# A change to a kernel

A Trainium2 kernel in raw Bass for eight cores. Each change is traced through the code before it is run; then its result is given, and at the end why.

## The inputs

From the reference program:

~~~python
kernel_name = 'mk_seq_preln_d1_jaxref_2048_dafc48'
def setup_inputs(seed: int = 0):
    np.random.seed(seed)
    _w = jnp.asarray
    def _L0_attn_setup():
        import jax, jax.numpy as jnp
        import numpy as np
        B, S, H = (8, 1024, 2048)
        NH, DK, DV = (16, 128, 128)
        EPS = 1e-05
        def _rms_norm(x, w):
            norm = jax.lax.rsqrt(jnp.mean(x * x, axis=-1, keepdims=True) + EPS)
            return x * norm * w
        key = jax.random.key(seed)
        ks = jax.random.split(key, 5)
        sc = 0.02
        return {'x': jax.random.normal(ks[0], (B, S, H), dtype=jnp.float32), 'Wq': jax.random.normal(ks[1], (H, NH * DK), dtype=jnp.float32) * sc, 'Wf': jax.random.normal(ks[2], (H, NH * DK), dtype=jnp.float32) * sc, 'Wi': jax.random.normal(ks[3], (H, H), dtype=jnp.float32) * sc, 'Wo': jax.random.normal(ks[4], (H, H), dtype=jnp.float32) * sc, 'g_weight': jnp.ones((H,), dtype=jnp.float32)}
    _L0_attn_in = _L0_attn_setup()
    def _L0_ffn_setup():
        import jax, jax.numpy as jnp
        import numpy as np
        B, S, D, FF, E = (4, 2048, 2048, 8192, 2)
        key = jax.random.key(seed)
        k0, k1, k2, k3, k4 = jax.random.split(key, 5)
        s = 0.02
        return {'hidden_states': jax.random.normal(k0, (B, S, D), jnp.float32), 'gate_w': jax.random.normal(k1, (E, D), jnp.float32) * s, 'w_gate': jax.random.normal(k2, (E, FF, D), jnp.float32) * s, 'w_up': jax.random.normal(k3, (E, FF, D), jnp.float32) * s, 'w_down': jax.random.normal(k4, (E, D, FF), jnp.float32) * s}
    _L0_ffn_in = _L0_ffn_setup()
    _d = {
        "L0_attn_x": _L0_attn_in["x"],
        "L0_attn_Wq": _L0_attn_in["Wq"],
        "L0_attn_Wf": _L0_attn_in["Wf"],
        "L0_attn_Wi": _L0_attn_in["Wi"],
        "L0_attn_Wo": _L0_attn_in["Wo"],
        "L0_attn_g_weight": _L0_attn_in["g_weight"],
        "L0_ffn_gate_w": _L0_ffn_in["gate_w"],
        "L0_ffn_w_gate": _L0_ffn_in["w_gate"],
        "L0_ffn_w_up": _L0_ffn_in["w_up"],
        "L0_ffn_w_down": _L0_ffn_in["w_down"],
    }
    _x0 = _d["L0_attn_x"]
    _d["L0_attn_x"] = jax.random.normal(jax.random.fold_in(jax.random.key(seed), 1), (8, 2048, 2048), dtype=_x0.dtype)
    del _x0
    return _d
~~~

## The kernel

This version passes the check below. Parts that the changes do not touch are left out, as marked.

~~~python
import math
import numpy as np
from contextlib import ExitStack
import concourse.bass as bass
import concourse.mybir as mybir
from concourse.bass_utils import run_bass_kernel_spmd
F32 = mybir.dt.float32
BF16 = mybir.dt.bfloat16
I32 = mybir.dt.int32
AF = mybir.ActivationFunctionType
ALU = mybir.AluOpType
H = 2048
NK = 16
NH = 16
DK = 128
FF = 8192
NF = FF // 128
NE = 2
EPS = 1e-5
# ... lines 20 to 32 stand in the diff
        if name == set_name:
            eng.add_instruction(mybir.InstLoadActFuncSet(
                name=nc.get_next_instruction_name(), act_func_set_id=idx, ins=[], outs=[]))
            return
    raise ValueError(set_name)
def build_program(T=2048, scratch_kind="Internal"):
    CH = T // 128
    NSL = T // 512
    assert T == 2048
    nc = bass.Bass("TRN2", target_bir_lowering=False)
    def dram(name, shape, dt=F32, kind="ExternalInput"):
        return nc.dram_tensor(name, shape, dt, kind=kind).ap()
# ... lines 45 to 53 left out
    crt = dram("crt", [128, 64])
    ctab = dram("ctab", [128, (NU + len(TILES)) * NU])
    tinit = dram("tinit", [2 * CAP, 2])
    czero = dram("czero", [128, H])
    gwt = dram("gwt", [128, NH])
    cones = dram("cones", [128, 128])
    cident = dram("cident", [128, 128])
    ctri = dram("ctri", [128, 256])
    cbias = dram("cbias", [128, 8])
    q_s = dram("q_s", [T // 128, 128, H], BF16, kind=scratch_kind)
    g_s = dram("g_s", [T // 128, 128, H], F32, kind=scratch_kind)
    k_s = dram("k_s", [T // 128, 128, H], BF16, kind=scratch_kind)
    v_s = dram("v_s", [T // 128, 128, H], BF16, kind=scratch_kind)
    o_s = dram("o_s", [NH, 128, T], BF16, kind=scratch_kind)
    x1_d = dram("x1_d", [4 * (T + 128), 512], F32, kind=scratch_kind)
    xln_d = dram("xln_d", [T + 128, H], BF16, kind=scratch_kind)
    tab_d = dram("tab_d", [2 * CAP, 2], F32, kind=scratch_kind)
    out_s = dram("out_s", [4 * (T + 128), 512], F32, kind="ExternalOutput")
    TOP = ExitStack()
    with TOP:
        E = TOP.enter_context
        def sem(name):
            return E(nc.semaphore(name))
        onesb = E(nc.sbuf_tensor("onesb", [128, 128], BF16))
        onesf = E(nc.sbuf_tensor("onesf", [128, 128], F32))
        identb = E(nc.sbuf_tensor("identb", [128, 128], BF16))
        trif = E(nc.sbuf_tensor("trif", [128, 256], BF16))
# ... lines 81 to 83 left out
        crts = E(nc.sbuf_tensor("crts", [128, 64], F32))
        idxu = E(nc.sbuf_tensor("idxu", [128, NU], I32))
# ... lines 86 to 90 left out
        def barrier():
            with nc.Block() as blk:
                tgt = bar_n[0] + 5
                def mk(e):
                    e.drain()
# ... lines 96 to 105 left out
        s_c2 = sem("s_c2")
        s_pcg = sem("s_pcg")
# ... lines 108 to 119 left out
        with ExitStack() as ph01:
# ... lines 121 to 125 left out
            with ExitStack() as ph:
                Ep = ph.enter_context
                xsq = [Ep(nc.sbuf_tensor(f"xsq{i}", [128, T], BF16)) for i in range(2)]
                t0a = Ep(nc.sbuf_tensor("t0a", [128, T], F32))
                t0b = Ep(nc.sbuf_tensor("t0b", [128, T], F32))
                ssum = [Ep(nc.psum_tensor(f"ssum{i}", [128, 512], F32)) for i in range(NSL)]
                ssq = [Ep(nc.psum_tensor(f"ssq{i}", [128, 512], F32)) for i in range(NSL)]
                blk = Ep(nc.Block())
                @blk.gpsimd
                def _(g):
                    g.dma_start(out=onesb[:], in_=cones).then_inc(s_cst, 16)
                    g.dma_start(out=identb[:], in_=cident).then_inc(s_cst, 16)
                    g.dma_start(out=trif[:], in_=ctri).then_inc(s_cst, 16)
                    for k in range(NK):
                        g.dma_start(out=xb[:, k * T:(k + 1) * T], in_=x_fm[k]).then_inc(s_x0, 16)
                    for k in range(NK):
                        g.dma_start(out=wbuf[0][:, k * 1024:(k + 1) * 1024],
                                    in_=wq[k][:, 0:1024]).then_inc(s_wh[0], 16)
                    g.dma_start(out=xln_d[T:T + 128, :], in_=czero).then_inc(s_pcg, 16)
                @blk.sync
                def _(sy):
                    sy.dma_start(out=onesf[:], in_=cones).then_inc(s_cpl, 16)
                    sy.dma_start(out=gwtile[:], in_=gwt).then_inc(s_cpl, 16)
                    sy.dma_start(out=cbt[:], in_=cbias).then_inc(s_cpl, 16)
                    sy.dma_start(out=tokw[:], in_=ctokw).then_inc(s_c2, 16)
                    sy.dma_start(out=crts[:], in_=crt).then_inc(s_c2, 16)
                    sy.dma_start(out=tab_d, in_=tinit).then_inc(s_c2, 16)
                    for c in range(4):
                        sy.dma_start(out=x1_d[4 * T + 128 * c:4 * T + 128 * (c + 1), :],
                                     in_=czero[:, c * 512:(c + 1) * 512]).then_inc(s_c2, 16)
                @blk.scalar
                def _(s_):
                    _preload_set(nc, s_, "natural_log_exp_and_others")
                    s_.wait_ge(s_x0, 16 * NK)
                    for k in range(NK):
                        if k >= 2:
# ... lines 162 to 164 left out
                    for ns in range(NSL):
# ... lines 166 to 168 left out
                        s_.drain()
                        s_.activation(rrep[:, sl], t0a[:, sl], AF.Exp, scale=-0.5).then_inc(s_r0, 1)
                @blk.tensor
                def _(t):
                    t.wait_ge(s_cst, 48)
                    t.wait_ge(s_x0, 16 * NK)
                    for k in range(NK):
                        t.wait_ge(s_sq, k + 1)
                        for ns in range(NSL):
# ... lines 178 to 180 left out
                            mm = t.matmul(ssq[ns][:], onesb[:], xsq[k % 2][:, sl],
                                          start=(k == 0), stop=(k == NK - 1))
                        mm.then_inc(s_mst, 1)
                @blk.vector
                def _(v):
                    for ns in range(NSL):
                        v.wait_ge(s_mst, NK)
                        sl = slice(ns * 512, (ns + 1) * 512)
                        v.tensor_scalar(mrep[:, sl], ssum[ns][:], 1.0 / H, None, ALU.mult)
                        v.drain()
                        v.tensor_tensor(t0a[:, sl], mrep[:, sl], mrep[:, sl], ALU.mult)
                        v.drain()
                        v.scalar_tensor_tensor(t0b[:, sl], ssq[ns][:], 1.0 / H, t0a[:, sl],
                                               ALU.mult, ALU.subtract).then_inc(s_v0, 1)
            NT = T // 512
            with ExitStack() as ph:
# ... lines 197 to 204 left out
                pp = [Ep(nc.psum_tensor(f"pp{i}", [128, 512], F32)) for i in range(6)]
# ... lines 206 to 235 left out
                def _(v):
                    v.wait_ge(s_r0, NSL)
                    for k in range(NK):
                        xk = xb[:, k * T:(k + 1) * T]
                        v.tensor_tensor(t1a[:], xk, mrep[:], ALU.subtract)
                        v.drain()
                        v.tensor_tensor(xk, t1a[:], rrep[:], ALU.mult).then_inc(s_ln1, 1)
                        v.drain()
                    nf = 0
                    for gi, (mat, hidx, dd, nt) in enumerate(groups):
# ... lines 246 to 250 left out
                        v.drain()
                        v.scalar_tensor_tensor(stf[gi % 3][:], e_td[:], 0.5, e_tc[gi % 3][:],
                                               ALU.mult, ALU.subtract).then_inc(s_ev2, 1)
                        v.drain()
# ... lines 255 to 268 left out
                def _(t):
                    for gi, (mat, hidx, dd, nt) in enumerate(groups):
                        if gi == 2:
                            t.wait_ge(s_ln1, NK)
                        if gi == 0 or groups[gi - 1][1] != hidx:
                            t.wait_ge(s_wh[hidx % 2], 16 * NK * (hidx // 2 + 1))
# ... lines 275 to 277 left out
                        if mat < 2:
                            dlo = (dd % 8) * 128
                            for k in range(NK):
                                if gi < 2:
                                    t.wait_ge(s_ln1, k + 1)
                                mm = t.matmul(pp[gi % 6][:],
# ... lines 284 to 286 left out
                        else:
                            for k in range(NK):
                                mm = t.matmul(pp[gi % 6][:],
# ... lines 290 to 292 left out
                        mm.then_inc(s_mmP, 1)
# ... lines 294 to 303 left out
                def _(s_):
                    s_.preload_act_table(AF.Silu)
                    for gi, (mat, hidx, dd, nt) in enumerate(groups):
# ... lines 307 to 311 left out
                        if mat == 0:
                            s_.activation(stq[gi % 3][:], pp[gi % 6][:], AF.Silu).then_inc(s_evP, 1)
                        elif mat == 1:
                            s_.activation(e_ta[gi % 3][:], pp[gi % 6][:], AF.Abs)
                            s_.drain()
                            s_.activation(e_tb[gi % 3][:], e_ta[gi % 3][:], AF.Exp, scale=-1.0)
                            s_.drain()
# ... lines 319 to 322 left out
                            s_.drain()
# ... lines 324 to 369 left out
        with ExitStack() as ph:
# ... lines 371 to 437 left out
            def _(s_):
                _preload_set(nc, s_, "natural_log_exp_and_others")
                for ci in range(CH):
# ... lines 441 to 446 left out
                    s_.drain()
                    s_.activation(e1t[:], AA[ci % 2][:], AF.Exp, scale=1.0, bias=bcol(2))
                    s_.drain()
# ... lines 450 to 470 left out
            def _(v):
# ... lines 472 to 474 left out
                v.drain()
                v.engine_nop().then_inc(s_pz, 1)
                for ci in range(CH):
# ... lines 478 to 485 left out
                    v.drain()
# ... lines 487 to 496 left out
                    v.tensor_tensor(qe[:], qsl[:, cc * H:(cc + 1) * H],
                                    e1t[:], ALU.mult).then_inc(s_ke, 1)
                    for pr in range(NH // 2):
                        v.wait_ge(s_s1, 8 * ci + pr + 1)
                        v.tensor_tensor(ssb[:, pr * 256:(pr + 1) * 256], sp[pr % 2][:], trif[:],
                                        ALU.mult).then_inc(s_m1, 1)
# ... lines 503 to 506 left out
                    for hd in range(NH):
                        v.wait_ge(s_s4, 8 * ci + hd // 2 + 1)
                        v.scalar_tensor_tensor(hsl(hst, hd), hsl(hst, hd), ecC[:, hd:hd + 1],
                                               hp[(hd // 2) % 2][:, (hd % 2) * 128:(hd % 2 + 1) * 128],
                                               ALU.mult, ALU.add).then_inc(s_h4, 1)
# ... lines 512 to 584 left out
        with ExitStack() as ph:
# ... lines 586 to 589 left out
            osq = Ep(nc.sbuf_tensor("osq", [128, NH * 512], BF16))
# ... lines 591 to 608 left out
            selb = Ep(nc.sbuf_tensor("selb", [128, CH], BF16))
            cntb = Ep(nc.sbuf_tensor("cntb", [128, CH + 1], BF16))
# ... lines 611 to 617 left out
            oneh = Ep(nc.sbuf_tensor("oneh", [128, NU], F32))
            utab = Ep(nc.sbuf_tensor("utab", [128, NU + len(TILES)], F32))
            pw = [Ep(nc.psum_tensor(f"pw{i}", [128, 512], F32)) for i in range(6)]
            pst = Ep(nc.psum_tensor("pst", [128, CH], F32))
            prk = Ep(nc.psum_tensor("prk", [128, CH + 1], F32))
            blk = Ep(nc.Block())
            @blk.gpsimd
            def _(g):
                for k in range(NK):
                    g.dma_start(out=wob[:, k * H:(k + 1) * H], in_=wo[k]).then_inc(s_wo, 16)
                g.wait_ge(s_c2, 16 * 7)
                for i in range(CH):
                    g.wait_ge(s_pos, i + 1)
                    g.indirect_dma_start(
                        out=tab_d, out_offset=bass.IndirectOffsetOnAxis(ap=posi[:, i:i + 1], axis=0),
                        in_=tokw[:, 2 * i:2 * i + 2], in_offset=None).then_inc(s_tab, 16)
                g.wait_ge(s_tab, 16 * CH)
# ... lines 635 to 671 left out
            def _(s_):
# ... lines 673 to 686 left out
                for i in range(CH):
                    if i % 4 == 0:
                        s_.wait_ge(s_ssq, i // 4 + 1)
                        s_.activation(lnr[:, i:i + 4], pst[:, i:i + 4], AF.Ln, scale=1.0 / H, bias=bcol(0))
                        s_.drain()
# ... lines 692 to 694 left out
                    s_.drain()
# ... lines 696 to 706 left out
            def _(v):
                def rank_to_row(i):
                    v.wait_ge(s_rk, i + 1)
                    v.tensor_tensor(pa[:, i:i + 1], crts[:, i:i + 1], prk[:, i:i + 1], ALU.subtract)
                    v.drain()
                    v.scalar_tensor_tensor(pb[:, i:i + 1], prk[:, i:i + 1], -1.0, pa[:, i:i + 1],
                                           ALU.add, ALU.subtract)
                    v.drain()
                    v.scalar_tensor_tensor(posi[:, i:i + 1], pb[:, i:i + 1], self_[:, i:i + 1],
                                           pa[:, i:i + 1], ALU.mult, ALU.add).then_inc(s_pos, 1)
                v.wait_ge(s_gd, 48)
                v.tensor_tensor(gdt[:], gdt[:], xt[2][:], ALU.subtract)
                v.memset(cntb[:, 0:1], 0.0)
                v.drain()
                v.tensor_reduce(gsum[:], gdt[:], mybir.AxisListType.X, ALU.add)
                v.wait_ge(s_c2, 16 * 7)
                for i in range(CH):
                    x1 = xt[i % 3]
                    c = slice(i, i + 1)
                    v.wait_ge(s_r3, i // 4 + 1)
                    v.wait_ge(s_xt[i % 3], 16 * (i // 3 + 1))
                    for db in range(4):
                        v.wait_ge(s_mm3, 4 * i + db + 1)
                        xs_ = x1[:, db * 512:(db + 1) * 512]
                        v.scalar_tensor_tensor(xs_, pw[(4 * i + db) % 6][:], r3t[:, c], xs_,
                                               ALU.mult, ALU.add).then_inc(s_ev3, 1)
                    v.drain()
                    for db in range(4):
                        v.bn_stats(st6[i % 2][:, db * 6:(db + 1) * 6], x1[:, db * 512:(db + 1) * 512])
                    v.drain()
# ... lines 737 to 739 left out
                    v.drain()
# ... lines 741 to 743 left out
                    v.scalar_tensor_tensor(nbt[:, c], mv[i % 2][:, 0:1], -1.0, rlt[:, c],
                                           ALU.mult, ALU.mult).then_inc(s_nb, 1)
                    v.drain()
                    v.tensor_tensor(ndc[:, c], t1c[:, c], rlt[:, c], ALU.mult)
                    v.drain()
                    v.scalar_tensor_tensor(abc_[:, c], ndc[:, c], -1.0, ndc[:, c],
                                           ALU.mult, ALU.max).then_inc(s_nd, 1)
                    v.tensor_single_scalar(self_[:, c], ndc[:, c], 0.0, ALU.is_le)
                    v.tensor_single_scalar(selb[:, c], ndc[:, c], 0.0, ALU.is_le)
                    v.drain()
                    v.tensor_tensor(cntb[:, i + 1:i + 2], cntb[:, c], selb[:, c],
                                    ALU.add).then_inc(s_sel, 1)
# ... lines 756 to 759 left out
                    v.drain()
                    v.reciprocal(tokw[:, 2 * i + 1:2 * i + 2], exc[:, c])
                    v.drain()
# ... lines 763 to 765 left out
                v.drain()
                v.tensor_scalar(thr[:], crts[:, 16:16 + CH], n0t[:, 0:1], None, ALU.is_lt)
                v.drain()
                v.tensor_reduce(p0t[:], thr[:], mybir.AxisListType.X, ALU.add)
                v.drain()
                v.tensor_scalar(oneh[:], crts[:, 32:32 + NU], p0t[:, 0:1], None, ALU.is_equal)
                v.drain()
                ct3 = ctabs[:].rearrange("p (c j) -> p c j", j=NU)
                for c in range(NU + len(TILES)):
                    v.tensor_tensor(ct3[:, c, :], ct3[:, c, :], oneh[:], ALU.mult)
# ... lines 776 to 784 stand in the diff
                def rank(i):
                    t.wait_ge(s_sel, i + 1)
                    if i >= 1:
                        t.wait_ge(s_pos, i)
                    mm = t.matmul(prk[:, i:i + 1], trif[:, 0:128], selb[:, i:i + 1],
                                  start=True, stop=(i == 0))
                    if i >= 1:
                        mm = t.matmul(prk[:, i:i + 1], onesb[:], cntb[:, i:i + 1],
                                      start=False, stop=True)
                    mm.then_inc(s_rk, 1)
                t.wait_ge(s_wo, 16 * NK)
                for i in range(CH):
                    s = i // 4
                    tc = (i % 4) * 128
                    if i % 4 == 0:
# ... lines 800 to 802 left out
                        for j in range(4):
                            for hd in range(NH):
                                c0 = hd * 512 + j * 128
                                mm = t.matmul(pst[:, i + j:i + j + 1], osq[:, c0:c0 + 128],
                                              onesb[:, 0:1], start=(hd == 0), stop=(hd == NH - 1))
                        mm.then_inc(s_ssq, 1)
                    for db in range(4):
# ... lines 810 to 812 left out
                        for k in range(NK):
                            mm = t.matmul(pw[gd % 6][:],
# ... lines 815 to 817 left out
                        mm.then_inc(s_mm3, 1)
# ... lines 819 to 825 left out
        s_tg = [sem("s_tg0"), sem("s_tg1")]
        s_idx = sem("s_idx")
# ... lines 828 to 830 left out
        s_ws = [sem(f"s_ws{i}") for i in range(NSLOT)]
        s_mg = sem("s_mg")
        s_mu = sem("s_mu")
        s_sil = sem("s_sil")
# ... lines 835 to 850 stand in the diff
                        out.append((f, tl, off, w, q == 0, q == len(subs[TILES[tl]]) - 1))
                        off += w
            return out
# ... lines 854 to 919 stand in the diff
                    u = gunits[gi][j]
                    if q >= 2:
                        g.wait_ge(s_tp, 2 * (q - 1))
                    g.indirect_dma_start(
                        out=xg[q % 2][:], out_offset=None, in_=xln_d,
# ... lines 925 to 931 stand in the diff
                    g.indirect_dma_start(
# ... lines 933 to 960 stand in the diff
                gather_weights(1)
# ... lines 962 to 1000 stand in the diff
                n_tp = [0]
                def fill_xs(j):
                    for hf in range(2):
                        s_.wait_ge(s_tp, n_tp[0] + 1)
                        n_tp[0] += 1
                        dst = xs[:].rearrange("p (k t) -> p k t", k=NK)[
                            :, hf * 8:(hf + 1) * 8, j * 128:(j + 1) * 128]
                        s_.copy(dst, tpv[hf].rearrange("p (k t) -> p k t", k=8)).then_inc(s_xs, 1)
                for j in range(n_a):
# ... lines 1010 to 1060 stand in the diff
                    for hf in range(2):
                        if q >= 1:
                            t.wait_ge(s_xs, 2 * q + hf - 1)
                        for k in range(8):
                            kk = hf * 8 + k
                            mm = t.transpose(tpv[hf][:, k * 128:(k + 1) * 128],
                                             xg[q % 2][:, kk * 128:(kk + 1) * 128], identb[:])
                        mm.then_inc(s_tp, 1)
# ... lines 1069 to 1123 stand in the diff
            e = 0 if bits >> i & 1 else 1
            tab[p0, NU + i] = e
            for _ in range(size):
                tab[p0, u] = nxt[e]
# ... lines 1128 to 1130 left out
def _layout_inputs(L0_attn_x, L0_attn_Wq, L0_attn_Wf, L0_attn_Wi, L0_attn_Wo,
# ... lines 1132 to 1140 left out
    wall[:, :NF, :, :H] = w_gate.reshape(NE, NF, 128, NK, 128).transpose(0, 1, 4, 3, 2).reshape(
        NE, NF, 128, H)
    wall[:, :NF, :, H:] = w_up.reshape(NE, NF, 128, NK, 128).transpose(0, 1, 4, 3, 2).reshape(
        NE, NF, 128, H)
    wall[:, NF:] = w_down.reshape(NE, 4, 512, 8, 8, 128).transpose(0, 1, 3, 5, 4, 2).reshape(
        NE, 32, 128, 2 * H)
    tok = np.arange(T, dtype=np.float32).reshape(T // 128, 128).T
    ctokw = np.zeros((128, T // 128, 2), np.float32)
    ctokw[:, :, 0] = tok
    crt = np.zeros((128, 64), np.float32)
# ... lines 1151 to 1157 stand in the diff
        "wq": kslab(L0_attn_Wq),
        "wf": kslab(L0_attn_Wf),
        "wi": kslab(L0_attn_Wi),
        "wo": kslab(L0_attn_Wo),
        "wall": wall,
        "grep": np.ascontiguousarray(np.broadcast_to(gate_w.reshape(NE, 1, H), (NE, 128, H))),
        "ctokw": ctokw.reshape(128, -1),
        "crt": crt,
        "ctab": np.ascontiguousarray(np.broadcast_to(_unit_table().T.reshape(1, -1), (128, (NU + len(TILES)) * NU))),
        "tinit": tinit,
        "czero": np.zeros((128, H), np.float32),
# ... lines 1169 to 1171 left out
        "ctri": np.tile(np.triu(np.ones((128, 128), np.float32)), (1, 2)),
        "cbias": np.tile(np.array([EPS, 1.0, SH + LNC, -SH, SH, 0.0, 0.0, 0.0],
# ... lines 1174 to 1180 left out
        in_maps.append(dict(shared, x_fm=xf, x_tm=xb))
# ... lines 1182 to 1185 left out
    T = L0_attn_x.shape[1]
# ... lines 1187 to 1195 left out
    return np.stack(outs, axis=0)
~~~

## The check

Each version is built for the chip and then run in the instruction-level simulator with its race detector on. The run must end, and the outputs must be finite and agree with the reference within bounds. A version can fail by a data race, a semaphore race, a deadlock, NaN or inf, wrong values, a read of memory that it has not written, or a refusal by the build. The simulator fills memory that was never written with NaN and refuses most reads of bytes that still belong to an earlier tile.

## Change 1, to the kernel above

~~~diff
--- before.py
+++ after.py
@@ -20,13 +20,14 @@
 SH = 50.0
 LNC = math.log(1.0 / math.sqrt(DK))
 ACL = -135.0
-TILES = (6, 5, 3, 2, 1)
-GROUPS = ((0,), (1, 4), (2, 3))
+TILES = (8, 2, 4, 4)
+GROUPS = ((2, 3), (0, 1))
 NU = sum(TILES)
 CAP = NU * 128
 NBLK = 96
-NSLOT = 7
-NSEG = 6
+NSLOT = 6
+FC = 8
+NCH = NF // FC
 def _preload_set(nc, eng, set_name):
     from concourse.hw_specs import get_activation_tables
     for idx, name in enumerate(get_activation_tables(nc.m.arch).keys()):
@@ -776,9 +777,9 @@
                 v.drain()
                 v.tensor_reduce(utab[:], ct3, mybir.AxisListType.X, ALU.add)
                 v.drain()
-                v.tensor_scalar(idxu[:], utab[:, 0:NU], crts[:, 49:50], None, ALU.add)
+                v.tensor_scalar(idxu[:], utab[:, 0:NU], crts[:, 60:61], None, ALU.add)
                 v.tensor_scalar(idxw[:], utab[:, NU:NU + len(TILES)], float(NBLK * 128),
-                                crts[:, 49:50], ALU.mult, ALU.add)
+                                crts[:, 60:61], ALU.mult, ALU.add)
                 v.drain()
             @blk.tensor
             def _(t):
@@ -835,16 +836,17 @@
         s_hm = sem("s_hm")
         s_my = sem("s_my")
         s_ye = sem("s_ye")
-        s_sg = [sem(f"s_sg{i}") for i in range(NSEG)]
-        s_sc = [sem(f"s_sc{i}") for i in range(NSEG)]
         ubase = [sum(TILES[:i]) for i in range(len(TILES))]
-        subs = {6: (3, 3), 5: (3, 2), 3: (3,), 2: (2,), 1: (1,)}
+        subs = {8: (4, 4), 7: (4, 3), 6: (3, 3), 5: (3, 2), 4: (4,), 3: (3,), 2: (2,), 1: (1,)}
         gunits = [[ubase[tl] + j for tl in grp for j in range(TILES[tl])] for grp in GROUPS]
         usl = max(len(g) for g in gunits)
         n_a = len(gunits[0])
+        s_yg = [sem(f"s_yg{j}") for j in range(usl)]
+        s_sc = [sem(f"s_sc{j}") for j in range(usl)]
+        ulead = [sum(len(gunits[j]) for j in range(gi)) for gi in range(len(GROUPS) + 1)]
         def gate_steps(gi):
             out = []
-            for f in range(NF):
+            for f in range(FC):
                 off = 0
                 for tl in GROUPS[gi]:
                     for q, w in enumerate(subs[TILES[tl]]):
@@ -854,66 +856,58 @@
         def down_steps(gi):
             out = []
             for db in range(4):
-                for cb in range(8):
-                    off = 0
-                    for tl in GROUPS[gi]:
-                        out.append((db, cb, tl, off, TILES[tl]))
-                        off += TILES[tl]
+                off = 0
+                for tl in GROUPS[gi]:
+                    out.append((db, tl, off, TILES[tl]))
+                    off += TILES[tl]
             return out
         gsteps = [gate_steps(gi) for gi in range(len(GROUPS))]
         dsteps = [down_steps(gi) for gi in range(len(GROUPS))]
-        gbase = [sum(len(gsteps[j]) for j in range(gi)) for gi in range(len(GROUPS) + 1)]
-        ybase = [sum(32 * len(gunits[j]) for j in range(gi)) for gi in range(len(GROUPS) + 1)]
-        ebase = [sum(4 * len(gunits[j]) for j in range(gi)) for gi in range(len(GROUPS) + 1)]
-        ulead = [sum(len(gunits[j]) for j in range(gi)) for gi in range(len(GROUPS) + 1)]
         stream = []
         freed = []
+        n = 0
+        y = 0
         for gi in range(len(GROUPS)):
-            n = gbase[gi]
-            for (f, tl, off, w, first, last) in gsteps[gi]:
-                n += 1
-                if first:
-                    stream.append((gi, 0, tl, f))
-                if last:
-                    freed.append((0, n))
-            n = ybase[gi]
-            for (db, cb, tl, off, size) in dsteps[gi]:
-                n += size
-                stream.append((gi, 1, tl, NF + db * 8 + cb))
-                freed.append((1, n))
+            for ch in range(NCH):
+                for (f, tl, off, w, first, last) in gsteps[gi]:
+                    n += 1
+                    if first:
+                        stream.append((gi, ch, 0, tl, ch * FC + f))
+                    if last:
+                        freed.append((0, n))
+                for (db, tl, off, size) in dsteps[gi]:
+                    y += size
+                    stream.append((gi, ch, 1, tl, NF + db * 8 + ch))
+                    freed.append((1, y))
         tp_at = {}
         for gi in range(1, len(GROUPS)):
             n_st = len(dsteps[gi - 1])
             for j in range(len(gunits[gi])):
-                tp_at[(gi - 1, 3 + (j * (n_st - 8)) // len(gunits[gi]))] = (gi, j)
+                tp_at.setdefault((gi - 1, (j * n_st) // len(gunits[gi])), []).append((gi, j))
         with ExitStack() as ph:
             Ep = ph.enter_context
             xs = Ep(nc.sbuf_tensor("xs", [128, NK * usl * 128], BF16))
-            hb = Ep(nc.sbuf_tensor("hb", [128, NF * usl * 128], BF16))
+            hb = Ep(nc.sbuf_tensor("hb", [128, FC * usl * 128], BF16))
+            yac = [Ep(nc.sbuf_tensor(f"yac{i}", [128, H], F32)) for i in range(usl)]
             wsl = [Ep(nc.sbuf_tensor(f"wsl{i}", [128, 2 * H], BF16)) for i in range(NSLOT)]
-            seg = [Ep(nc.sbuf_tensor(f"seg{i}", [128, 512], F32)) for i in range(NSEG)]
             xg = [Ep(nc.sbuf_tensor(f"xg{i}", [128, H], BF16)) for i in range(2)]
-            tmp4 = [Ep(nc.sbuf_tensor(f"tmp4{i}", [128, 384], BF16)) for i in range(2)]
+            tmp4 = [Ep(nc.sbuf_tensor(f"tmp4{i}", [128, 512], BF16)) for i in range(2)]
             tabu = Ep(nc.sbuf_tensor("tabu", [128, 2 * NU], F32))
             idxt = Ep(nc.sbuf_tensor("idxt", [128, NU], I32))
             idx4 = Ep(nc.sbuf_tensor("idx4", [128, NU], I32))
-            ps = [Ep(nc.psum_tensor(f"ps{i}", [128, 512], F32)) for i in range(2, 8)]
-            pst_ = [Ep(nc.psum_tensor(f"pstb{i}", [128, 512], F32)) for i in range(2)]
+            pg = [Ep(nc.psum_tensor(f"pg{i}", [128, 512], F32)) for i in range(2)]
+            pu = [Ep(nc.psum_tensor(f"pu{i}", [128, 512], F32)) for i in range(2)]
+            py = [Ep(nc.psum_tensor(f"py{i}", [128, 512], F32)) for i in range(4)]
             blk = Ep(nc.Block())
-            tpv = [pst_[i][:].bitcast(BF16) for i in range(2)]
-            def seg_ops(gi):
-                return [(gi, db, j) for db in range(4) for j in range(len(gunits[gi]))]
-            segs = [x for gi in range(len(GROUPS)) for x in seg_ops(gi)]
+            tpv = [pg[i][:].bitcast(BF16) for i in range(2)]
             @blk.gpsimd
             def _(g):
                 n_xg = [0]
-                n_sg = [0]
-                n_sc = [0]
                 def table_rows(u):
                     g.indirect_dma_start(
                         out=tabu[:, 2 * u:2 * u + 2], out_offset=None, in_=tab_d,
                         in_offset=bass.IndirectOffsetOnAxis(ap=idxu[:, u:u + 1], axis=0)
-                    ).then_inc(s_tg[0 if u < n_a else 1], 16)
+                    ).then_inc(s_tg[0 if u in gunits[0] else 1], 16)
                 def gather_rows(gi, j):
                     q = n_xg[0]
                     n_xg[0] += 1
@@ -925,7 +919,7 @@
                         in_offset=bass.IndirectOffsetOnAxis(ap=idxt[:, u:u + 1], axis=0)
                     ).then_inc(s_xg[q % 2], 16)
                 def gather_weights(n):
-                    gi, kind, tl, blkno = stream[n]
+                    gi, ch, kind, tl, blkno = stream[n]
                     if n >= NSLOT:
                         k2, c2 = freed[n - NSLOT]
                         g.wait_ge(s_mu if k2 == 0 else s_my, c2)
@@ -933,28 +927,25 @@
                         out=wsl[n % NSLOT][:], out_offset=None, in_=wall.rearrange("e b p c -> (e b p) c"),
                         in_offset=bass.IndirectOffsetOnAxis(ap=idxw[:, tl:tl + 1], axis=0),
                         element_offset=blkno * 128 * 2 * H).then_inc(s_ws[n % NSLOT], 16)
-                def gather_seg(gi, db):
-                    for j in range(len(gunits[gi])):
-                        q = n_sg[0]
-                        n_sg[0] += 1
-                        u = gunits[gi][j]
-                        if q >= NSEG:
-                            g.wait_ge(s_sc[q % NSEG], 16 * (q // NSEG))
-                        g.indirect_dma_start(
-                            out=seg[q % NSEG][:], out_offset=None, in_=x1_d,
-                            in_offset=bass.IndirectOffsetOnAxis(ap=idx4[:, u:u + 1], axis=0),
-                            element_offset=db * 512).then_inc(s_sg[q % NSEG], 16)
-                def scatter_seg(gi, db):
-                    for j in range(len(gunits[gi])):
-                        q = n_sc[0]
-                        n_sc[0] += 1
-                        u = gunits[gi][j]
-                        g.wait_ge(s_ye, q + 1)
-                        g.indirect_dma_start(
-                            out=out_s, out_offset=bass.IndirectOffsetOnAxis(ap=idx4[:, u:u + 1], axis=0),
-                            in_=seg[q % NSEG][:], in_offset=None,
-                            element_offset=db * 512).then_inc(s_sc[q % NSEG], 16)
-                for u in range(n_a):
+                def gather_y(gi, j):
+                    u = gunits[gi][j]
+                    held = sum(j < len(gg) for gg in gunits[:gi])
+                    if held >= 1:
+                        g.wait_ge(s_sc[j], 64 * held)
+                    g.indirect_dma_start(
+                        out=yac[j][:], out_offset=None,
+                        in_=x1_d.rearrange("(t c) d -> t (c d)", c=4),
+                        in_offset=bass.IndirectOffsetOnAxis(ap=idxt[:, u:u + 1], axis=0)
+                    ).then_inc(s_yg[j], 16)
+                def scatter_y(gi, db, j):
+                    u = gunits[gi][j]
+                    nu = len(gunits[gi])
+                    g.wait_ge(s_ye, 4 * NCH * ulead[gi] + (NCH - 1) * 4 * nu + db * nu + j + 1)
+                    g.indirect_dma_start(
+                        out=out_s, out_offset=bass.IndirectOffsetOnAxis(ap=idx4[:, u:u + 1], axis=0),
+                        in_=yac[j][:, db * 512:(db + 1) * 512], in_offset=None,
+                        element_offset=db * 512).then_inc(s_sc[j], 16)
+                for u in gunits[0]:
                     table_rows(u)
                 g.wait_ge(s_pcg, 16)
                 gather_weights(0)
@@ -962,39 +953,47 @@
                 g.wait_ge(s_idx, 1)
                 for j in range(n_a):
                     gather_rows(0, j)
-                for u in range(n_a, NU):
-                    table_rows(u)
+                for u in range(NU):
+                    if u not in gunits[0]:
+                        table_rows(u)
                 for n in range(2, NSLOT):
                     gather_weights(n)
-                n = 0
-                pend = None
+                nb = NSLOT
                 for gi in range(len(GROUPS)):
-                    ng = NF * len(GROUPS[gi])
-                    for loc in range(ng):
-                        if n >= NSLOT:
-                            gather_weights(n)
-                        n += 1
-                        if loc == 8 and pend is not None:
-                            scatter_seg(*pend)
-                            pend = None
-                    per = 8 * len(GROUPS[gi])
-                    if gi == 0:
-                        g.wait_ge(s_idx, 2)
-                    for loc in range(len(dsteps[gi])):
-                        if n >= NSLOT:
-                            gather_weights(n)
-                        n += 1
-                        db = loc // per
-                        if loc % per == min(per - 1, 8):
-                            if pend is not None:
-                                scatter_seg(*pend)
-                            gather_seg(gi, db)
-                            pend = (gi, db)
-                        if (gi, loc) in tp_at:
-                            gather_rows(*tp_at[(gi, loc)])
-                scatter_seg(*pend)
-                for q in range(NSEG):
-                    g.wait_ge(s_sc[q], 16 * len(range(q, len(segs), NSEG)))
+                    nu = len(gunits[gi])
+                    ng = FC * len(GROUPS[gi])
+                    nd = len(dsteps[gi])
+                    for ch in range(NCH):
+                        for loc in range(ng + nd):
+                            if nb < len(stream):
+                                gather_weights(nb)
+                            nb += 1
+                            if ch == 0 and gi == 0 and loc < nu:
+                                gather_y(0, loc)
+                            if ch == 0 and gi >= 1:
+                                pnd = len(dsteps[gi - 1])
+                                per = pnd // 4
+                                pu_ = len(gunits[gi - 1])
+                                if loc % per == per - 1 and loc // per < 3:
+                                    for j in range(pu_):
+                                        scatter_y(gi - 1, 1 + loc // per, j)
+                                if 3 * per <= loc < 3 * per + nu:
+                                    gather_y(gi, loc - 3 * per)
+                            if ch == NCH - 1 and gi + 1 < len(GROUPS):
+                                if loc >= ng and (gi, loc - ng) in tp_at:
+                                    for a in tp_at[(gi, loc - ng)]:
+                                        gather_rows(*a)
+                                if gi == 0 and loc == ng - 1:
+                                    g.wait_ge(s_idx, 2)
+                                if loc == ng + nd - 1:
+                                    for j in range(nu):
+                                        scatter_y(gi, 0, j)
+                gl = len(GROUPS) - 1
+                for db in range(4):
+                    for j in range(len(gunits[gl])):
+                        scatter_y(gl, db, j)
+                for j in range(usl):
+                    g.wait_ge(s_sc[j], 64 * sum(j < len(gg) for gg in gunits))
             @blk.scalar
             def _(s_):
                 _preload_set(nc, s_, "silu_and_others")
@@ -1010,51 +1009,58 @@
                     fill_xs(j)
                 n = 0
                 for gi in range(len(GROUPS)):
-                    for (f, tl, off, w, first, last) in gsteps[gi]:
-                        s_.wait_ge(s_mg, n + 1)
-                        if n >= 2:
-                            s_.wait_ge(s_hm, n - 1)
-                        s_.activation(tmp4[n % 2][:, 0:w * 128], pst_[n % 2][:, 0:w * 128],
-                                      AF.Silu).then_inc(s_sil, 1)
-                        n += 1
+                    for ch in range(NCH):
+                        for (f, tl, off, w, first, last) in gsteps[gi]:
+                            s_.wait_ge(s_mg, n + 1)
+                            if n >= 2:
+                                s_.wait_ge(s_hm, n - 1)
+                            s_.activation(tmp4[n % 2][:, 0:w * 128], pg[n % 2][:, 0:w * 128],
+                                          AF.Silu).then_inc(s_sil, 1)
+                            n += 1
                     for loc in range(len(dsteps[gi])):
-                        if (gi, loc) in tp_at:
-                            fill_xs(tp_at[(gi, loc)][1])
+                        for a in tp_at.get((gi, loc), []):
+                            fill_xs(a[1])
             @blk.vector
             def _(v):
                 tv = tabu[:].rearrange("p (u c) -> p u c", c=2)
-                for part, (lo, hi) in enumerate(((0, n_a), (n_a, NU))):
-                    v.wait_ge(s_tg[part], 16 * (hi - lo))
+                v.wait_ge(s_tg[0], 16 * n_a)
+                for tl in GROUPS[0]:
+                    lo, hi = ubase[tl], ubase[tl] + TILES[tl]
                     v.tensor_copy(idxt[:, lo:hi], tv[:, lo:hi, 0])
                     v.tensor_single_scalar(idx4[:, lo:hi], tv[:, lo:hi, 0], 4.0, ALU.mult)
-                    v.drain()
-                    v.engine_nop().then_inc(s_idx, 1)
+                v.drain()
+                v.engine_nop().then_inc(s_idx, 1)
+                v.wait_ge(s_tg[1], 16 * (NU - n_a))
+                for grp in GROUPS[1:]:
+                    for tl in grp:
+                        lo, hi = ubase[tl], ubase[tl] + TILES[tl]
+                        v.tensor_copy(idxt[:, lo:hi], tv[:, lo:hi, 0])
+                        v.tensor_single_scalar(idx4[:, lo:hi], tv[:, lo:hi, 0], 4.0, ALU.mult)
+                v.drain()
+                v.engine_nop().then_inc(s_idx, 1)
                 n = 0
-                q = 0
+                y = 0
                 for gi in range(len(GROUPS)):
-                    for (f, tl, off, w, first, last) in gsteps[gi]:
-                        v.wait_ge(s_sil, n + 1)
-                        v.wait_ge(s_mu, n + 1)
-                        c0 = f * usl * 128 + off * 128
-                        v.tensor_tensor(hb[:, c0:c0 + w * 128], tmp4[n % 2][:, 0:w * 128],
-                                        ps[n % 2][:, 0:w * 128], ALU.mult).then_inc(s_hm, 1)
-                        n += 1
-                    y = ybase[gi]
-                    for (db, cb, tl, off, size) in dsteps[gi]:
-                        for j in range(size):
-                            y += 1
-                            if cb < 7:
-                                continue
-                            u = gunits[gi][off + j]
-                            v.wait_ge(s_my, y)
-                            v.wait_ge(s_sg[q % NSEG], 16 * (q // NSEG + 1))
-                            v.scalar_tensor_tensor(seg[q % NSEG][:], ps[off + j][:],
-                                                   tabu[:, 2 * u + 1:2 * u + 2], seg[q % NSEG][:],
-                                                   ALU.mult, ALU.add).then_inc(s_ye, 1)
-                            q += 1
+                    for ch in range(NCH):
+                        for (f, tl, off, w, first, last) in gsteps[gi]:
+                            v.wait_ge(s_sil, n + 1)
+                            v.wait_ge(s_mu, n + 1)
+                            c0 = f * usl * 128 + off * 128
+                            v.tensor_tensor(hb[:, c0:c0 + w * 128], tmp4[n % 2][:, 0:w * 128],
+                                            pu[n % 2][:, 0:w * 128], ALU.mult).then_inc(s_hm, 1)
+                            n += 1
+                        for (db, tl, off, size) in dsteps[gi]:
+                            for j in range(off, off + size):
+                                u = gunits[gi][j]
+                                v.wait_ge(s_my, y + 1)
+                                if ch == 0 and db == 0:
+                                    v.wait_ge(s_yg[j], 16 * sum(j < len(gg) for gg in gunits[:gi + 1]))
+                                yv = yac[j][:, db * 512:(db + 1) * 512]
+                                v.scalar_tensor_tensor(yv, py[y % 4][:], tabu[:, 2 * u + 1:2 * u + 2], yv,
+                                                       ALU.mult, ALU.add).then_inc(s_ye, 1)
+                                y += 1
             @blk.tensor
             def _(t):
-                n_tp = [0]
                 def turn(gi, j):
                     q = ulead[gi] + j
                     t.wait_ge(s_xg[q % 2], 16 * (q // 2 + 1))
@@ -1069,55 +1075,63 @@
                 for j in range(n_a):
                     turn(0, j)
                 n = 0
+                y = 0
                 slot = -1
                 for gi in range(len(GROUPS)):
                     t.wait_ge(s_xs, 2 * ulead[gi + 1])
-                    for loc, (f, tl, off, w, first, last) in enumerate(gsteps[gi]):
-                        if first:
+                    for ch in range(NCH):
+                        for (f, tl, off, w, first, last) in gsteps[gi]:
+                            if first:
+                                slot += 1
+                                t.wait_ge(s_ws[slot % NSLOT], 16 * (slot // NSLOT + 1))
+                            wt = wsl[slot % NSLOT]
+                            if n >= 2:
+                                t.wait_ge(s_sil, n - 1)
+                            for k in range(NK):
+                                c0 = k * usl * 128 + off * 128
+                                mm = t.matmul(pg[n % 2][:, 0:w * 128], wt[:, k * 128:(k + 1) * 128],
+                                              xs[:, c0:c0 + w * 128], start=(k == 0), stop=(k == NK - 1))
+                            mm.then_inc(s_mg, 1)
+                            if n >= 2:
+                                t.wait_ge(s_hm, n - 1)
+                            for k in range(NK):
+                                c0 = k * usl * 128 + off * 128
+                                mm = t.matmul(pu[n % 2][:, 0:w * 128], wt[:, H + k * 128:H + (k + 1) * 128],
+                                              xs[:, c0:c0 + w * 128], start=(k == 0), stop=(k == NK - 1))
+                            mm.then_inc(s_mu, 1)
+                            n += 1
+                        ns_f = len(gsteps[gi]) // FC
+                        for loc, (db, tl, off, size) in enumerate(dsteps[gi]):
                             slot += 1
                             t.wait_ge(s_ws[slot % NSLOT], 16 * (slot // NSLOT + 1))
-                        wt = wsl[slot % NSLOT]
-                        if n >= 2:
-                            t.wait_ge(s_sil, n - 1)
-                        for k in range(NK):
-                            c0 = k * usl * 128 + off * 128
-                            mm = t.matmul(pst_[n % 2][:, 0:w * 128], wt[:, k * 128:(k + 1) * 128],
-                                          xs[:, c0:c0 + w * 128], start=(k == 0), stop=(k == NK - 1))
-                        mm.then_inc(s_mg, 1)
-                        if n >= 2:
-                            t.wait_ge(s_hm, n - 1)
-                        if loc < 2 and gi >= 1:
-                            t.wait_ge(s_ye, ebase[gi])
-                        for k in range(NK):
-                            c0 = k * usl * 128 + off * 128
-                            mm = t.matmul(ps[n % 2][:, 0:w * 128], wt[:, H + k * 128:H + (k + 1) * 128],
-                                          xs[:, c0:c0 + w * 128], start=(k == 0), stop=(k == NK - 1))
-                        mm.then_inc(s_mu, 1)
-                        n += 1
-                    t.wait_ge(s_hm, n)
-                    for loc, (db, cb, tl, off, size) in enumerate(dsteps[gi]):
-                        slot += 1
-                        t.wait_ge(s_ws[slot % NSLOT], 16 * (slot // NSLOT + 1))
-                        wt = wsl[slot % NSLOT]
-                        nu = len(gunits[gi])
-                        for j in range(size):
-                            if cb == 0 and db >= 1:
-                                t.wait_ge(s_ye, ebase[gi] + (db - 1) * nu + off + j + 1)
-                            for c in range(8):
-                                h0 = (cb * 8 + c) * usl * 128 + (off + j) * 128
-                                mm = t.matmul(ps[off + j][:], hb[:, h0:h0 + 128],
-                                              wt[:, c * 512:(c + 1) * 512],
-                                              start=(cb == 0 and c == 0), stop=(cb == 7 and c == 7))
-                            mm.then_inc(s_my, 1)
-                        if (gi, loc) in tp_at:
-                            turn(*tp_at[(gi, loc)])
+                            wt = wsl[slot % NSLOT]
+                            for j in range(off, off + size):
+                                if y >= 4:
+                                    t.wait_ge(s_ye, y - 3)
+                                for c in range(FC):
+                                    if loc == 0 and j == off and c >= FC - 2:
+                                        t.wait_ge(s_hm, n - (FC - 1 - c) * ns_f)
+                                    h0 = c * usl * 128 + j * 128
+                                    if loc == 0 and j == off and c == 0:
+                                        t.wait_ge(s_hm, n - 2 * ns_f)
+                                    mm = t.matmul(py[y % 4][:], hb[:, h0:h0 + 128],
+                                                  wt[:, c * 512:(c + 1) * 512],
+                                                  start=(c == 0), stop=(c == FC - 1))
+                                mm.then_inc(s_my, 1)
+                                y += 1
+                            if ch == NCH - 1:
+                                for a in tp_at.get((gi, loc), []):
+                                    turn(*a)
     return nc
 def _unit_table():
     tab = np.zeros((NU, NU + len(TILES)), np.float32)
     for p0 in range(NU):
         for bits in range(1 << len(TILES)):
-            if sum(TILES[i] for i in range(len(TILES)) if bits >> i & 1) == p0:
+            held = sum(TILES[i] for i in range(len(TILES)) if bits >> i & 1)
+            if p0 <= held <= p0 + NU - 17:
                 break
+        else:
+            assert p0 > 16
         nxt = [0, CAP]
         u = 0
         for i, size in enumerate(TILES):
@@ -1151,7 +1165,7 @@
     crt[:, 0:16] = tok + CAP
     crt[:, 16:32] = 128.0 * np.arange(16)
     crt[:, 32:32 + NU] = np.arange(NU)
-    crt[:, 49] = np.arange(128)
+    crt[:, 60] = np.arange(128)
     tinit = np.zeros((2 * CAP, 2), np.float32)
     tinit[:, 0] = T + np.arange(2 * CAP) % 128
     shared = {
~~~

### Trace

1. Hunks in order.
   - Constants: `TILES=(8,2,4,4)`, NU 18, CAP 2304, `GROUPS=((2,3),(0,1))`, NSLOT 6, FC 8, NCH 8.
   - Partition-number column of `crts` moves from 49 to 60, on device and host.
   - Semaphores `s_sg`/`s_sc[NSEG]` become `s_yg`/`s_sc[usl]`.
   - `stream`, `freed` and `tp_at` are rebuilt per chunk of 8 FF blocks.
   - `hb` shrinks, `seg` becomes `yac`, and PSUM becomes pg 2, pu 2, py 4.
   - Pool, ACT, DVE and PE loops are rewritten; `_unit_table` admits slack.

2. Table sizes. `crt[:, 32:32 + NU]` now fills 32..49, so column 49 is taken; both `idxu` and `idxw` read column 60, which the host writes as `arange(128)`. `ctab` is 22*18 wide and `ct3` uses j=NU. p0 counts 128c < n0, so it lies in 0..16. The rule `p0 <= held <= p0 + 1` with subset sums 0, 2, ..., 18 always finds one: p0=8 gives bits=1 (tile 0), p0=9 gives held 10 (tiles 0 and 1), p0=17 gives 18. Expert 1 keeps 18-held >= 17-p0 units. Rows stay below 2*CAP = 4608. Closed.

3. Space. xs 16*10*128*2 = 40960; hb 20480; yac 81920; wsl 49152; xg 8192; tmp4 2048; tables 288: 203040 bytes. The old sum is 24576+98304+57344+12288+8192+1536+272 = 202512. Growth is 528. Visible persistent tensors (onesb, onesf, identb, trif, crts and small ones) add about 2.1 KB, giving about 205.1 KB of about 208 KiB. The undisplayed declarations (81–83, 86–90) are not counted beyond names used elsewhere. PSUM is 8 banks exactly. Fits on what is printed.

4. Weight stream. Each chunk has 16 gate slots (8 f times 2 tiles) and 8 down slots; 2*8*24 = 384. Gate block is `ch * FC + f`, down block `NF + db * 8 + ch`. The host's w_down layout has (db, cb, p, c, 512), so chunk ch holds f = 8ch + c, matching `hb` offset `c * usl * 128`. `freed` appends on `last`, `stream` on `first`, one each per tile, so indices align. Pool iteration m loads m+6 after slot m is freed; the PE's `s_ws` target 16*(slot//6+1) matches. Does slot 6 get overwritten early? It waits for freed[0]=(0,1) on `s_mu`. Closed.

5. Gate pipeline. Group 0 has widths 4,4 (512 columns, one bank), group 1 has 4,4,2. Step n rewrites `pg[n%2]` after `s_sil >= n-1` and `pu[n%2]` after `s_hm >= n-1`, both meaning step n-2 is consumed. ACT rewrites `tmp4[n%2]` after the same `s_hm`. n runs on over chunks on all three engines: 8*16 = 128, then 8*24 more, ending at 320.

6. `hb` reads. In loc 0, j=0: c=0 waits n-2*ns_f, covering f 0..5; c=6 waits n-ns_f, c=7 waits n. With n=16, ns_f=2: 12, 14, 16. Correct. Could DVE overwrite `hb` for the next chunk while downs still read it? It waits `s_mu >= n+1`, raised by a PE matmul issued after all downs of the old chunk; the Trainium skill's TensorE page says MATMULs start and complete in program order. Closed.

7. Down pipeline. `py[y%4]` is rewritten after `s_ye >= y-3`, so y-4 has been read. DVE waits `s_my >= y+1`. A suspicion: `yac` is read in chunk ch+1 after a DVE write in chunk ch with no drain. Write y raises `s_ye`; the PE waits on `s_ye` up to y'-3 before the matmul whose `s_my` DVE awaits for y' = y+32 or y+40. Ordered by the round trip. Operands are one PSUM, one SBUF and a [P,1] scalar: legal.

8. `yac` loads. Group 0: Pool iterations loc 0..7 gather j=0..7 before any down slot. Each reads row idxt of `x1_d` seen as (T+128) by 2048, equal to 4t+db rows of 512. Dummy rows are zeroed by `czero`. DVE waits `s_yg[j] >= 16` at ch 0, db 0; later db parts are behind it in the same queue.

9. Group change. At gi 0, ch 7, loc 23 Pool issues scatters for db 0, waiting 224+j+1 on `s_ye`. In gi 1, ch 0, loc 1, 3, 5 issue db 1, 2, 3. At loc 6..15 `gather_y(1, 0..9)` waits `s_sc[j] >= 64` for j<8: exactly the four issued scatters, so a partial count cannot meet it. Does Pool's stop starve the PE cyclically? The wanted `s_ye` values come from group 0's downs, whose weights are long loaded; the PE at group 1's db 0 downs needs loc <= 15 only, whose weight loads wait on gate slots alone. No cycle. The last loop scatters all four db of group 1 and waits 128 or 64.

10. Transposes. `tp_at` gives loc 0:{0,1}, 1:{2}, 2:{3}, 3:{4}, 4:{5,6}, 5:{7}, 6:{8}, 7:{9}. Pool waits `s_idx >= 2` at loc 15 of chunk 7, then gathers after down loc k is done. For q=14 it waits s_tp >= 26, reached by unit 12 at loc 3. `tpv` aliases pg: the PE passed `s_hm >= n` in down loc 0, hence every `s_sil` is done; the next group waits `s_xs >= 36`. The `xs` overwrite follows transposes issued after all group 0 gates. ACT reaches its fills after group 0's activations, all of which are finished by then. Closed.

11. Index setup. Group 0 units are 10..17, group 1 0..9. `s_tg[1]` waits 160 for 10 units, all issued before weights 2..5. DVE's tile slices match ubase. Closed.

12. Padding rows. With held=p0+1, one unit is wholly padding. For p0=8 and p1=9, expert 1 has tiles 1, 2, 3, and the partial and empty units are j=6 and 7 of group 0. Their scatters run back to back with no wait between them and both name rows T+p of `out_s`. The DMA page of the Trainium skill says that issue on one queue does not order two writes. The values agree: weight 0 on a zero x1 row gives 0, and rows past T hold no token. In the old tiling held equals p0, and the partial units of such splits fall in groups separated by `s_sc` waits, so this overlap looks new. Whether the detector tracks rows of an indirect write is not shown; the old kernel left scatters of one db unordered over the whole tensor. This stays open, harmless to token rows.

13. Weighing. Counts, banks, slots and orders close. The riskiest new access is the reload of `yac[j]` for group 1, closed by `g.wait_ge(s_sc[j], 64 * held)`. The one open matter is unordered, equal-valued padding writes, which would show as a data race if indirect rows are compared. A pass is the likelier forecast.

Verdict before the run: it passes the check (chance of passing: 72 in 100).

### Result

The version failed with a data race.

~~~text
RaceCondition: Single-core race (core 0)
WRITE(out_s) without proper synchronization with prior op WRITE(out_s) that updates s_sc8 to 16, but this WRITE only waited on s_sc8 >= 0. Both are SDMA packets (numbered per (queue, engine) ring, over the whole run, in the order their producers registered them): prior is packet #626 on SWDGE queue 0 (qPoolDynamic) engine 3; current is packet #627 on SWDGE queue 0 (qPoolDynamic) engine 3: same ring (engine 3), but no packet from #626 up to (not including) #627 carries DMB or WB, and a bit on the later packet itself orders nothing before it. Remedy: DMB or WB on the earlier packet (or one betwe [cut]
Prior Instruction I-14114 :  PL DMACopy out=[dt.float32@out_s_set:[[512, 8704], [1, 512]]] in=[dt.float32@yac8_set:[[2048, 128], [1, 512]], dt.int32@idx4_set+8:[[18, 128], [1, 1]], R[Pool_last_index]] queue=qPoolDynamic mode=Copy oob_is_err=True cce_op=AluOpType.bypass single_packet=False ant_dge_precooked=False  update:S[s_sc8]+=16
Current Instruction I-14117 :  PL DMACopy out=[dt.float32@out_s_set:[[512, 8704], [1, 512]]] in=[dt.float32@yac9_set:[[2048, 128], [1, 512]], dt.int32@idx4_set+9:[[18, 128], [1, 1]], R[Pool_last_index]] queue=qPoolDynamic mode=Copy oob_is_err=True cce_op=AluOpType.bypass single_packet=False ant_dge_precooked=False  update:S[s_sc9]+=16
~~~

## Trying a fix

Step 12 found this fault. In the message, I-14114 scatters `yac8` (unit 8), and I-14117 scatters `yac9` (unit 9) after `s_sc8 >= 0` only. Padding rows collide. `scatter_y` must wait for the previous potentially padded unit's scatter in both groups, without changing table sizes.

~~~diff
--- before.py
+++ after.py
@@ -942,4 +942,9 @@
                     nu = len(gunits[gi])
                     g.wait_ge(s_ye, 4 * NCH * ulead[gi] + (NCH - 1) * 4 * nu + db * nu + j + 1)
+                    pads = [i for i, x in enumerate(gunits[gi])
+                            if any(0 < ubase[tl] + TILES[tl] - x <= 2 for tl in GROUPS[gi])]
+                    if j in pads[1:]:
+                        p = pads[pads.index(j) - 1]
+                        g.wait_ge(s_sc[p], 64 * sum(p < len(gg) for gg in gunits[:gi]) + 16 * (db + 1))
                     g.indirect_dma_start(
                         out=out_s, out_offset=bass.IndirectOffsetOnAxis(ap=idx4[:, u:u + 1], axis=0),
~~~

Padding lies only in the last two units of a tile: j 2, 3, 6, 7 in group 0 and 6, 7, 8, 9 in group 1. Each now waits for every scatter issued so far on its predecessor's semaphore, so no partial count suffices. Different db parts name different rows. The targets are 16 to 64, plus 64 where group 0 held the slot; each is already issued, so no deadlock follows. No space is added. The remaining risk is a fault in the last scatters or the values. Chance of passing: 90 in 100.

The patched version passed the check.

The run confirms that the waits in `scatter_y` close the race; the patched version was not run on a chip. The patch cures the fault for every split, if the left-out table lines fill tiles in order. The forecast's "Each now waits" is too wide: j 2 in group 0 and j 6 in group 1 have no predecessor and do not wait. Given up is overlap between tail scatters, padded or not. Distinct padding rows in `tinit` would be another way, but 18 units leave 256 padding slots, so `x1_d`, `xln_d` and `out_s` would need more than their 128 token rows past T.

## Why change 1 failed

The Trainium skill's DMA page says that two DMAs on one queue are not ordered, so two scatters that name one row race unless something orders them, as a wait on the first one's full count does. Before the change the units numbered 17 and held equalled p0, which kept each expert to one padded unit; the scatters of one db were unordered there too. On a chip both writes carry 0 (zero row, weight 0), so only the checker objects.

The trace in hindsight. Step 12 reached the cause: "Their scatters run back to back with no wait between them and both name rows T+p of `out_s`." It then left the matter open because the values agree, and step 13 forecast a pass. The check fails two unordered writes of the same DRAM rows, whatever their values, so equal bytes close nothing.

Step 12's example, p0=8 with j=6 and 7, is a correct instance. The printed table shows that it is not special. Subset sums of 8, 2, 4, 4 are all even, so for any count not a multiple of 128 one expert's last two units are padded, and each tile lies whole in one group. That made the race near certain.

The step's account of the old tiling holds for its own p0=8 but not for every split. At p0=11 the first match is `bits` = 3, so expert 0 ends in tile 1 and expert 1 in tile 4, both in group (1, 4). Where the count is not a multiple of 128, their padding rows overlap. The old kernel likely escaped such a split by its inputs (not run). The patched version would order such a pair too, since its list of tail units spans all tiles of a group.

To carry over. When a tiling or a grouping changes, list for every split the rows that the padding slots name in scatters issued without a wait between them, within one expert and across both. Two unordered writes of equal values to one row are still a race for this checker.
